# A change to a kernel

A Trainium2 kernel in raw Bass for eight cores. Each change is traced through the code before it is run; then its result is given, and at the end why.

## The inputs

From the reference program:

~~~python
kernel_name = 'mk_seq_preln_d1_jaxref_2048_a7bc33'
def setup_inputs(seed: int = 0):
    np.random.seed(seed)
    _w = jnp.asarray
    def _L0_attn_setup():
        import jax, jax.numpy as jnp
        import numpy as np
        import math
        B, T, D = (2, 2048, 2048)
        H, G, DQ, DV = (16, 4, 128, 128)
        REP = H // G
        ROPE_THETA = 10000.0
        def _rope(x):
            t = x.shape[2]
            inv_freq = 1.0 / ROPE_THETA ** (jnp.arange(0, DQ, 2, dtype=jnp.float32) / DQ)
            freqs = jnp.arange(t, dtype=jnp.float32)[:, None] * inv_freq[None, :]
            freqs = jnp.repeat(freqs, 2, axis=-1)
            cos, sin = (jnp.cos(freqs), jnp.sin(freqs))
            x2 = x.reshape(*x.shape[:-1], DQ // 2, 2)
            rot = jnp.stack([-x2[..., 1], x2[..., 0]], axis=-1).reshape(x.shape)
            return x * cos + rot * sin
        def _alibi(t):
            slopes = 2.0 ** (-jnp.arange(1, H + 1, dtype=jnp.float32) * 8.0 / H)
            pos = jnp.arange(t, dtype=jnp.float32)
            diff = jnp.abs(pos[:, None] - pos[None, :])
            return -diff[None, :, :] * slopes[:, None, None]
        key = jax.random.key(seed)
        ks = jax.random.split(key, 5)
        s = 0.02
        return {'hidden_states': jax.random.normal(ks[0], (B, T, D), jnp.float32), 'Wq': jax.random.normal(ks[1], (D, H * DQ), jnp.float32) * s, 'Wk': jax.random.normal(ks[2], (D, G * DQ), jnp.float32) * s, 'Wv': jax.random.normal(ks[3], (D, G * DV), jnp.float32) * s, 'Wo': jax.random.normal(ks[4], (H * DV, D), jnp.float32) * s, 'bo': jnp.zeros((D,), jnp.float32)}
    _L0_attn_in = _L0_attn_setup()
    def _L0_ffn_setup():
        import jax, jax.numpy as jnp
        import numpy as np
        GROUP_SIZE = 64
        def ternary_quant(w_fp32, g=GROUP_SIZE):
            w = w_fp32.astype(jnp.bfloat16)
            w_g = w.reshape(-1, g)
            scale = jnp.clip(jnp.mean(jnp.abs(w_g), axis=-1, keepdims=True), 1e-08, None)
            q = jnp.clip(jnp.round(w_g / scale), -1, 1)
            w_hat = (q * scale).reshape(w.shape)
            return w + jax.lax.stop_gradient(w_hat - w)
        def rms_norm(x):
            eps = jnp.finfo(x.dtype).eps.astype(jnp.float32)
            xf = x.astype(jnp.float32)
            inv = jax.lax.rsqrt(jnp.mean(xf * xf, axis=-1, keepdims=True) + eps)
            return (xf * inv).astype(x.dtype)
        key = jax.random.key(seed)
        k1, k2, k3 = jax.random.split(key, 3)
        B, S, D = (2, 2048, 2048)
        H = 4 * D
        x = jax.random.normal(k1, (B, S, D), dtype=jnp.float32).astype(jnp.bfloat16)
        w_gate_up = jax.random.normal(k2, (2 * H, D), dtype=jnp.float32) * 0.02
        w_proj = jax.random.normal(k3, (D, H), dtype=jnp.float32) * 0.02
        return {'x': x, 'w_gate_up': w_gate_up, 'w_proj': w_proj}
    _L0_ffn_in = _L0_ffn_setup()
    _d = {
        "L0_attn_hidden_states": _L0_attn_in["hidden_states"],
        "L0_attn_Wq": _L0_attn_in["Wq"],
        "L0_attn_Wk": _L0_attn_in["Wk"],
        "L0_attn_Wv": _L0_attn_in["Wv"],
        "L0_attn_Wo": _L0_attn_in["Wo"],
        "L0_attn_bo": _L0_attn_in["bo"],
        "L0_ffn_w_gate_up": _L0_ffn_in["w_gate_up"],
        "L0_ffn_w_proj": _L0_ffn_in["w_proj"],
    }
    _x0 = _d["L0_attn_hidden_states"]
    _d["L0_attn_hidden_states"] = jax.random.normal(jax.random.fold_in(jax.random.key(seed), 1), (2, 4096, 2048), dtype=_x0.dtype)
    del _x0
    return _d
~~~

## The kernel

This version passes the check below. Parts that the changes do not touch are left out, as marked.

~~~python
import numpy as np
import ml_dtypes
from contextlib import ExitStack
import concourse.bass as bass
import concourse.mybir as mybir
F32 = mybir.dt.float32
BF16 = mybir.dt.bfloat16
AF = mybir.ActivationFunctionType
ALU = mybir.AluOpType
AX = mybir.AxisListType
BF = ml_dtypes.bfloat16
SOFTCAP = 30.0
ROPE_THETA = 10000.0
LN_EPS = 1e-5
RMS_EPS = float(np.finfo(np.float32).eps)
SCALE_MIN = float(np.float32(BF(1e-8)))
T, D, H, G, HFF = 4096, 2048, 16, 4, 8192
DC = D // 128
NT, NCH = T // 128, T // 512
ORDER = (2, 0, 3, 4, 1, 5, 6, 7)
NSTEP = 144
NSLOT = 8
OWN = 128 * NSLOT
GW = G * 128
REP = H // G
# ... lines 26 to 28 left out
NBLK = NB1 + DC * 4
BASE = 16512
KB = 1024
CS = 1.0 / (SOFTCAP * float(np.sqrt(128.0)))
SLOPES = [float(np.float32(2.0) ** np.float32(-(h + 1) * 8.0 / H)) for h in range(H)]
def tiles_of(lane):
    return [lane + 4 * k for k in range(8)] + [t for t in range(NT) if t % 4 != lane]
def quad(b):
    return (b, 8 + 3 * b, 9 + 3 * b, 10 + 3 * b)
def wo_dc(n):
    return n if n < DC else 2 * DC - 1 - n
def wo_slot(n):
    return n % 6 if n < DC else (wo_slot(2 * DC - 1 - n) if n < DC + 6 else wo_slot(n - 6))
def wo_loaded(n):
    return n < DC or n >= DC + 6
def wo_count(n):
    return sum(1 for k in range(n + 1) if wo_loaded(k) and wo_slot(k) == wo_slot(n))
GROUPS = ([(blk, tc) for tc in range(2) for blk in range(4)]
          + [(blk, tc) for blk in range(4, NB1) for tc in range(2)])
def done(blk):
    if blk < 4:
        return 5 + blk
    return 2 * blk + 2 if blk < NB1 else 2 * NB1 + blk - NB1 + 1
def gate_count(blk, tc):
    return blk + 1 + tc if blk >= 4 else 2 * tc + blk // 2 + 1
def up_count(blk, tc):
    return blk + tc if blk >= 5 else 2 * tc + blk // 2 + 1
def chunk_items(ci, kinds):
    return [(kind, ci, i) for kind in kinds for i in range(4)]
ITEMS = (chunk_items(0, "TK") + chunk_items(1, "TK") + chunk_items(0, "V") + chunk_items(1, "V")
         + [("Q", 1, h) for h in range(H)] + chunk_items(2, "TKV") + chunk_items(3, "TKV")
         + chunk_items(4, "TKV") + [("Q", 4, h) for h in range(H)]
         + chunk_items(5, "TKV") + chunk_items(6, "TKV") + chunk_items(7, "TKV"))
NPRE = 28
NFRONT = 4
SHARE = [4, 4, 4, 12]
for n_items, n_steps in ((12, 7), (40, 28), (12, 20), (12, 24)):
    SHARE += [n_items * (i + 1) // n_steps - n_items * i // n_steps for i in range(n_steps)]
SHARE += [0] * (NSTEP - len(SHARE))
STEPS = [(k, g, b) for k in range(NSLOT) for g in range(G) for b in range(k + 1)]
def place(item):
    return ITEMS.index(item)
def ended(item):
    return sum(1 for it in ITEMS[:place(item) + 1] if it[0] != "T")
def roped(item):
    return sum(1 for it in ITEMS[:place(item)] if it[0] in "KQ")
def valued(item):
    return sum(1 for it in ITEMS[:place(item)] if it[0] == "V")
def queried(item):
    return sum(1 for it in ITEMS[:place(item)] if it[0] == "Q")
def first_bank(item):
    return sum(2 if it[0] == "T" else 1 for it in ITEMS[:place(item)])
BANK_USE = [(it, j) for it in ITEMS for j in range(2 if it[0] == "T" else 1)]
def step_items(n):
    first = NPRE + sum(SHARE[:n])
    return ITEMS[first:first + SHARE[n]]
def diagonals(w):
    return sum(1 for v in range(w + 1) if STEPS[v // 2][0] == STEPS[v // 2][2])
def half_items(w):
    items = step_items(w // 2)
    cut = (len(items) + 1) // 2
    return items[cut:] if w % 2 else items[:cut]
def last_rotation(ci):
    return ("Q", ci, H - 1) if ci in (1, 4) else ("K", ci, 3)
def bf16_parts(v):
    v = np.asarray(v, dtype=np.float32)
    hi = v.astype(BF)
    r = v - hi.astype(np.float32)
    mid = r.astype(BF)
    return [hi, mid, (r - mid.astype(np.float32)).astype(BF)]
def x_slot(n):
    return n % 4 if n < 8 else n % 2
def x_count(n):
    return sum(1 for m in range(n + 1) if x_slot(m) == x_slot(n))
def x_before(n):
    return max([m for m in range(n) if x_slot(m) == x_slot(n)], default=-1)
def host_inputs(ins):
# ... lines 106 to 115 left out
    wo = np.asarray(ins["Wo"], dtype=np.float32).reshape(H, 128, 128, DC)
# ... lines 117 to 131 left out
    for c in range(8):
# ... lines 133 to 147 left out
        in_maps.append(dict(
            x_all=xs, wq=wqt, wk=wkt, wv=wvt,
            wo=wot, bo_fm=bo_fm, wt=wt,
            cos_fm=cos_fm, sin_fm=sin_fm,
            ident=np.eye(128, dtype=BF), ones_sq=np.ones((128, 128), dtype=BF),
            blk4=np.kron(np.eye(32, dtype=np.float32), np.ones((4, 4), dtype=np.float32)).astype(BF),
            x_ofm=np.ascontiguousarray(
                xs[:OWN, :].T.reshape(128, DC, OWN).transpose(1, 0, 2)).reshape(D, OWN),
            biask=biask, biasq=biasq, causal=(dist <= 0).astype(BF),
        ))
    return in_maps
def assemble(results):
    out = np.empty((2, T, D), dtype=np.float32)
    for c in range(8):
        b, lane = c // 4, c % 4
        qall = (np.array(tiles_of(lane)[:NSLOT])[:, None] * 128 + np.arange(128)[None, :]).reshape(-1)
        out[b, qall, :] = results[c]["out_fm"].reshape(DC, 128, OWN).transpose(2, 1, 0).reshape(OWN, D)
    return out
SEMS = ("const wk0 wk1 wk2 wk3 wv atab tab xt0 xt1 xt2 xt3 wq0 wq1 wq2 bns bna half vareps rstd lnout ltp levac proj rope vevac "
        "qk tanh expo mask pv cevac dcopy recip ctx "
        "wo0 wo1 wo2 wo3 wo4 wo5 xin0 xin1 xin2 xin3 womm wores x1copy x1sq x1stat s2small s2rs ln2 x1store "
        "raw0 raw1 raw2 raw3 wpart wtot wsc wabs wsgn wmask wmul wq grp gate up sq sqmm "
        "r2small r2ln r2rs x1ld0 x1ld1 oscale oadd out0 out1").split()
class Prog:
    pass
def build():
    nc = bass.Bass("TRN2", target_bir_lowering=False)
    P = Prog()
    P.nc = nc
    top = ExitStack()
    EI, EO = "ExternalInput", "ExternalOutput"
    ap = {}
    for n_, sh, dt_, kd in [
        ("x_all", [T, D], F32, EI),
        ("wq", [H * 128, DC * 128], F32, EI), ("wk", [G * 128, D], F32, EI),
        ("wv", [128, DC * GW], F32, EI), ("wo", [H * 128, D], F32, EI),
        ("bo_fm", [128, DC], F32, EI),
        ("wt", [NBLK * 128, 2048], F32, EI), ("x_ofm", [D, OWN], F32, EI),
        ("cos_fm", [128, T], F32, EI), ("sin_fm", [128, T], F32, EI),
        ("ident", [128, 128], BF16, EI), ("ones_sq", [128, 128], BF16, EI), ("blk4", [128, 128], BF16, EI),
        ("biask", [128, 1024], BF16, EI), ("biasq", [128, H * 128], BF16, EI), ("causal", [128, 512], BF16, EI),
        ("out_fm", [D, OWN], F32, EO),
        ("x1s", [D, OWN], F32, "Internal"),
    ]:
        ap[n_] = nc.dram_tensor(n_, sh, dt_, kind=kd).ap()
    P.ap = ap
    P.s = {s: top.enter_context(nc.semaphore(s)) for s in SEMS}
    P.pq = top.enter_context(nc.psum_tensor("pq4", [128, 2048], F32))
    P.p4 = top.enter_context(nc.psum_tensor("pf4t", [128, 512], F32))
    P.p5 = top.enter_context(nc.psum_tensor("pf5t", [128, 512], F32))
    P.p6 = top.enter_context(nc.psum_tensor("pf6t", [128, 512], F32))
    P.p7 = top.enter_context(nc.psum_tensor("pf7t", [128, 512], F32))
    b = {}
    P.b = b
    def at(off, name, shape, dtype):
        b[name] = nc.alloc_sbuf_tensor_at(name, shape, dtype, offset=BASE + off)
        size = shape[1] * (4 if dtype == F32 else 2)
        end = off + (size + 31) // 32 * 32
        assert BASE + end <= 229344, name
        return end
# ... lines 208 to 269 left out
    for i in range(4):
        o = at(o, f"aw{i}", [128, 2048], BF16)
    o = at(o, "hn", [128, NH2 * OWN], BF16)
    o = at(9 * KB, "rbc", [128, OWN], F32)
    for i in (0, 1):
        o = at(o, f"x1l{i}", [128, OWN], F32)
        o = at(o, f"obuf{i}", [128, 512], F32)
    block = top.enter_context(nc.Block())
    block.tensor(lambda e: pe_program(e, P))
    block.scalar(lambda e: act_program(e, P))
    block.vector(lambda e: dve_program(e, P))
    block.gpsimd(lambda e: pool_program(e, P))
    block.sync(lambda e: sp_program(e, P))
    top.close()
    return nc
def pf(P, i, tw=512):
    if i < 4:
        return P.pq[:, i * 512: i * 512 + tw]
    return (P.p4, P.p5, P.p6, P.p7)[i - 4][:, 0:tw]
def own(P, name, dc, tc):
    return P.b[name][:, dc * OWN + tc * 512: dc * OWN + tc * 512 + 512]
def key_tile(P, g, st):
    o = (st // 4) * 2048 + g * 512 + (st % 4) * 128
    return P.b["kfm"][:, o:o + 128]
def value_tile(P, st):
    o = (7 - st // 4) * 2048 + (st % 4) * 512
    return P.b["vtm"][:, o:o + 512]
def q_cols(P, k, g):
    o = k * 2048 + g * 512
    return P.b["qctx"][:, o:o + 512]
def ctx_half(P, hc, tc):
    return P.b["qctx"][:, tc * 8192:(tc + 1) * 8192].rearrange("p (k f) -> p k f", f=2048)[:, :, hc * 128:hc * 128 + 128]
def lnfm(P, ci):
    return P.b["lnfm1" if ci == 0 else "lnfm0"]
def probs(P, w, i):
    return P.b[f"pr{w % 4}"][:, i * 512:(i + 1) * 512]
def chunk(P, k, c):
    return P.b[f"aw{k % 4}"][:, c * 128:(c + 1) * 128]
def sum_bank(P, k):
    return pf(P, (6 if k < 4 else 4) + k % 2)
def pe_program(e, P):
    s, b, pq = P.s, P.b, P.pq
    ident, ones = b["ident_sb"], b["ones_sq_sb"]
    e.wait_ge(s["const"], 64)
    def wait_bank(u):
        if u >= 2:
            (kind, ci, i), j = BANK_USE[u - 2]
            if kind == "T":
                e.wait_ge(s["levac"], 2 * (4 * ci + i) + j + 1)
            elif kind == "V":
                e.wait_ge(s["vevac"], valued((kind, ci, i)) + 1)
            else:
                e.wait_ge(s["rope"], 4 * roped((kind, ci, i)) + 3)
    def project(item):
        kind, ci, i = item
        u = first_bank(item)
        ln = lnfm(P, ci)
        if kind == "T":
            n = 4 * ci + i
            e.wait_ge(s["lnout"], n + 1)
            for j in range(2):
                wait_bank(u + j)
                tp = pf(P, 6 + (u + j) % 2).bitcast(BF16)
                for c in range(8):
                    m = e.transpose(tp[:, c * 128:(c + 1) * 128],
                                    b[f"ln1tm{n % 2}"][:, (8 * j + c) * 128:(8 * j + c + 1) * 128], ident[:])
                m.then_inc(s["ltp"], 1)
            return
        bank = pf(P, 6 + u % 2)
        wait_bank(u)
        if kind == "Q":
            n = queried(item)
            e.wait_ge(s[f"wq{n % 3}"], 16 * (n // 3 + 1))
            for dc in range(DC):
                m = e.matmul(bank, b[f"wqh{n % 3}"][:, dc * 128:(dc + 1) * 128], ln[:, dc * 512:(dc + 1) * 512],
                             start=(dc == 0), stop=(dc == DC - 1))
        elif kind == "K":
            if i == 0:
                e.wait_ge(s["levac"], 8 * ci + 8)
            if ci == 0:
                e.wait_ge(s[f"wk{i}"], 16)
            for dc in range(DC):
                m = e.matmul(bank, b["wkb"][:, i * D + dc * 128: i * D + dc * 128 + 128],
                             ln[:, dc * 512:(dc + 1) * 512], start=(dc == 0), stop=(dc == DC - 1))
        else:
            if ci == 0 and i == 0:
                e.wait_ge(s["wv"], 16)
            for dc in range(DC):
                m = e.matmul(bank, ln[:, dc * 512 + i * 128: dc * 512 + i * 128 + 128],
                             b["wvb"][:, dc * GW:(dc + 1) * GW], start=(dc == 0), stop=(dc == DC - 1))
        m.then_inc(s["proj"], 1)
    def scores(w):
        n, half = divmod(w, 2)
        k, g, bq = STEPS[n]
        if w >= 2:
            e.wait_ge(s["tanh"], w - 1)
        else:
            e.wait_ge(s["atab"], 48)
        for j in range(2):
            r = 32 * (2 * half + j)
            e.matmul(pf(P, 2 * half + j), b["biask_sb"][r:r + 32, (k - bq) * 128:(k - bq + 1) * 128],
                     b["biasq_sb"][r:r + 32, g * 512:(g + 1) * 512], start=True, stop=False)
        e.wait_ge(s["rope"], 4 * roped(("Q", 4 if k >= 4 else 1, 4 * g + 3)) + 4)
        last = max(ORDER.index(st // 4) for st in quad(bq))
        e.wait_ge(s["rope"], 4 * roped(("K", last, g)) + 4)
        for j in range(2):
            m = e.matmul(pf(P, 2 * half + j), key_tile(P, g, quad(bq)[2 * half + j]), q_cols(P, k, g),
                         start=False, stop=True)
        m.then_inc(s["qk"], 1)
    def weighted(w):
        n, half = divmod(w, 2)
        k, g, bq = STEPS[n]
        if bq == k:
            e.wait_ge(s["mask"], diagonals(w))
        else:
            e.wait_ge(s["expo"], w + 1)
        if bq == 0 and half == 0 and n:
            e.wait_ge(s["cevac"], 4 * k + g)
            e.wait_ge(s["dcopy"], 4 * k + g)
        last = max(ORDER.index(st // 4) for st in quad(bq))
        e.wait_ge(s["vevac"], valued(("V", last, 3)) + 1)
        first, end = bq == 0 and half == 0, bq == k and half == 1
        for j in range(2):
            e.matmul(P.p4[:], value_tile(P, quad(bq)[2 * half + j])[:, g * 128:(g + 1) * 128], probs(P, w, j),
                     start=first and j == 0, stop=end and j == 1)
        for j in range(2):
            m = e.matmul(P.p5[:], ones[:], probs(P, w, j), start=first and j == 0, stop=end and j == 1)
        m.then_inc(s["pv"], 1)
    for item in ITEMS[:NPRE]:
        project(item)
    scores(0)
    scores(1)
    for w in range(2 * NSTEP):
        if w < 2 * NFRONT and w % 2 == 0:
            for item in step_items(w // 2):
                project(item)
        if w + 2 < 2 * NSTEP:
            scores(w + 2)
        if w >= 2 * NFRONT:
            for item in half_items(w):
                project(item)
        if w:
            weighted(w - 1)
    weighted(2 * NSTEP - 1)
    e.wait_ge(s["ctx"], 32)
    def block_sum(k):
        e.wait_ge(s["wabs"], k + 1)
        if k == 4:
            e.wait_ge(s["s2small"], 2)
        if k >= 2:
            e.wait_ge(s["wsc"], 2 * (k - 2) + 1)
        for c in range(4):
            m = e.matmul(sum_bank(P, k), b["blk4_sb"][:], b[f"aw{k % 4}"][:, c * 512:(c + 1) * 512],
                         start=(c == 0), stop=(c == 3))
        m.then_inc(s["wtot"], 1)
    def ln2_stat(n):
        tc, dc = divmod(n, DC)
        e.wait_ge(s["x1copy"], n + 1)
        if n == DC:
            e.wait_ge(s["wsc"], 8)
        e.matmul(pf(P, 4 + 2 * tc), b["ones_sq_sb"][:], b[f"x1b{n % 2}"][:], start=(dc == 0), stop=(dc == DC - 1))
        e.wait_ge(s["x1sq"], n + 1)
        e.matmul(pf(P, 5 + 2 * tc), b["ones_sq_sb"][:], b[f"x1q{n % 2}"][:], start=(dc == 0), stop=(dc == DC - 1)
                 ).then_inc(s["x1stat"], 1)
    for n in range(2 * DC):
        tc = n // DC
        wo = b[f"wob{wo_slot(n)}"]
        e.wait_ge(s[f"wo{wo_slot(n)}"], 16 * wo_count(n))
        if n >= 4:
            e.wait_ge(s["wores"], n - 3)
        for hc in range(H):
            m = e.matmul(pf(P, n % 4), wo[:, hc * 128:(hc + 1) * 128], ctx_half(P, hc, tc),
                         start=(hc == 0), stop=(hc == H - 1))
        m.then_inc(s["womm"], 1)
        if n in (5, 8, 11, 14):
            block_sum((n - 5) // 3)
        if n >= 2:
            ln2_stat(n - 2)
    def square_sum(hc):
        e.wait_ge(s["sq"], hc + 1)
        if hc == 0:
            e.wait_ge(s["s2small"], 6)
        for tc in range(2):
            m = e.matmul(pf(P, 6 + tc), b["ones_sq_sb"][:], b[f"sq{hc % 2}"][:, tc * 512: tc * 512 + 512],
                         start=(hc == 0), stop=(hc == NH2 - 1))
        m.then_inc(s["sqmm"], 1)
    for g, (blk, tc) in enumerate(GROUPS):
        if tc == 0 or blk < 4:
            e.wait_ge(s["wq"], blk + 1)
        if g < 4:
            e.wait_ge(s["wores"], 29 + g)
        else:
            pb, pt = GROUPS[g - 4]
            if pb % 2:
                e.wait_ge(s["up"], up_count(pb, pt))
            else:
                e.wait_ge(s["gate"], gate_count(pb, pt))
        for c in range(DC):
            if g == 0 or g == 4:
                e.wait_ge(s["ln2"], 32 * tc + 2 * c + 2)
            m = e.matmul(pf(P, g % 4), chunk(P, blk, c), own(P, "ln2x", c, tc), start=(c == 0), stop=(c == DC - 1))
            if c == (12 if blk < 4 else 4) and tc == 1 and blk >= 1:
                block_sum(blk + 3)
            if c == 8:
# ... lines 474 to 479 left out
    for k in range(NB1, NBLK):
# ... lines 481 to 489 left out
        for c in range(16):
            hc = 16 * sb + c
            for tc in range(2):
                if db == 0 and c == 15:
                    e.wait_ge(s["up"], up_count(2 * hc + 1, tc))
                m = e.matmul(pf(P, 2 * (db % 2) + tc), chunk(P, k, c), own(P, "hn", hc, tc),
                             start=(hc == 0), stop=(hc == NH2 - 1))
# ... lines 497 to 501 left out
def act_program(e, P):
    s, b = P.s, P.b
    def project(item):
        kind, ci, i = item
        u = first_bank(item)
        if kind == "T":
            n = 4 * ci + i
            if i == 0 and ci >= 2:
                e.wait_ge(s["proj"], ended(item))
            for j in range(2):
                e.wait_ge(s["ltp"], 2 * n + j + 1)
                e.copy(out=lnfm(P, ci)[:].rearrange("p (dc n) -> p dc n", n=512)
                       [:, 8 * j:8 * j + 8, i * 128:(i + 1) * 128],
                       in_=pf(P, 6 + (u + j) % 2).bitcast(BF16).rearrange("p (k n) -> p k n", n=128)
                       ).then_inc(s["levac"], 1)
        elif kind == "V":
            e.wait_ge(s["proj"], ended(item))
            e.activation(out=value_tile(P, 4 * ORDER[ci] + i), in_=pf(P, 6 + u % 2), func=AF.Copy
                         ).then_inc(s["vevac"], 1)
    def leave(n):
        k, g, bq = STEPS[n]
        e.wait_ge(s["pv"], 2 * n + 2)
        e.activation(out=q_cols(P, k, g), in_=P.p4[:], func=AF.Copy).then_inc(s["cevac"], 1)
        if n >= 1:
            e.wait_ge(s["ctx"], 4 * k + g)
        e.activation(out=b["dsb"][:], in_=P.p5[:], func=AF.Copy).then_inc(s["dcopy"], 1)
    for item in ITEMS[:NPRE]:
        project(item)
    def expo(w):
        e.wait_ge(s["tanh"], w + 1)
        if w >= 4:
            e.wait_ge(s["pv"], w - 3)
        e.activation(out=b[f"pr{w % 4}"][:], in_=b[f"u{w % 2}"][:], func=AF.Exp, scale=SOFTCAP).then_inc(s["expo"], 1)
# ... lines 535 to 557 left out
    leave(NSTEP - 1)
    e.wait_ge(s["ctx"], 32)
    def weight_parts(k):
        e.wait_ge(s[f"raw{k % 4}"], 16 * (k // 4 + 1))
        if k >= 4:
            e.wait_ge(s["grp"], done(k - 4))
        e.activation(out=b[f"aw{k % 4}"][:], in_=b[f"raw{k % 4}"][:], func=AF.Abs).then_inc(s["wabs"], 1)
        e.wait_ge(s["wabs"], k + 1)
        e.activation(out=b[f"raw{k % 4}"][:], in_=b[f"raw{k % 4}"][:], func=AF.Sign).then_inc(s["wsgn"], 1)
    def half_rstd(tc):
        e.wait_ge(s["s2small"], 4 * tc + 4)
        e.activation(out=b["smr"][:], in_=b["smv"][:], func=AF.Ln).then_inc(s["s2rs"], 1)
        e.wait_ge(s["s2rs"], 2 * tc + 1)
        e.activation(out=b["smr"][:], in_=b["smr"][:], func=AF.Exp, scale=-0.5).then_inc(s["s2rs"], 1)
    def square(hc):
        e.wait_ge(s["up"], up_count(2 * hc + 1, 1))
        if hc >= 2:
            e.wait_ge(s["sqmm"], hc - 1)
        e.activation(out=b[f"sq{hc % 2}"][:], in_=b["hn"][:, hc * OWN:(hc + 1) * OWN], func=AF.Square
                     ).then_inc(s["sq"], 1)
    for n in range(2 * DC):
        tc = n // DC
        x1 = own(P, "x1", wo_dc(n), tc)
        e.wait_ge(s["wores"], n + 1)
        if n >= 2:
            e.wait_ge(s["x1stat"], n - 1)
        e.activation(out=b[f"x1b{n % 2}"][:], in_=x1, func=AF.Copy).then_inc(s["x1copy"], 1)
        e.activation(out=b[f"x1q{n % 2}"][:], in_=x1, func=AF.Square).then_inc(s["x1sq"], 1)
        if n in (3, 6, 9, 12):
            weight_parts(n // 3 - 1)
        if n == 18:
            half_rstd(0)
    half_rstd(1)
    for g, (blk, tc) in enumerate(GROUPS):
        if blk % 2 == 0:
            hc = blk // 2
            e.wait_ge(s["grp"], g + 1)
            if hc == 12 and tc == 0:
                e.wait_ge(s["ln2"], 4 * DC)
                e.wait_ge(s["x1store"], 32 * DC)
            e.activation(out=own(P, "hn", hc, tc), in_=pf(P, g % 4), func=AF.Silu).then_inc(s["gate"], 1)
        if tc == 1:
            weight_parts(blk + 4)
            if blk % 2 == 0 and blk >= 2:
                square(blk // 2 - 1)
    for k in range(NB1, NBLK):
# ... lines 604 to 614 left out
def dve_program(e, P):
    s, b = P.s, P.b
    def group_scales(k):
        e.wait_ge(s["wtot"], k + 1)
        e.reduce_sum(b[f"wpart{k % 2}"][:].unsqueeze(2), sum_bank(P, k).rearrange("p (c j) -> p j c", c=4), axis=AX.X
                     ).then_inc(s["wpart"], 1)
        e.wait_ge(s["wpart"], k + 1)
        e.tensor_scalar(b[f"wsc{k % 4}"][:], b[f"wpart{k % 2}"][:], 1.0 / 64, SCALE_MIN, ALU.mult, ALU.max
                        ).then_inc(s["wsc"], 1)
        e.wait_ge(s["wsc"], 2 * k + 1)
        e.tensor_scalar(b[f"wth{k % 4}"][:], b[f"wsc{k % 4}"][:], 0.5, None, ALU.mult).then_inc(s["wsc"], 1)
    def ternary(k):
        a3 = b[f"aw{k % 4}"][:].rearrange("p (c j) -> p c j", c=16)
        e.wait_ge(s["wsc"], 2 * k + 2)
        e.wait_ge(s["wabs"], k + 1)
        e.tensor_tensor(a3, a3, b[f"wth{k % 4}"][:].unsqueeze(1).broadcast_to([128, 16, 128]), ALU.is_gt
                        ).then_inc(s["wmask"], 1)
        e.wait_ge(s["wmask"], k + 1)
        e.tensor_tensor(a3, a3, b[f"wsc{k % 4}"][:].unsqueeze(1).broadcast_to([128, 16, 128]), ALU.mult
                        ).then_inc(s["wmul"], 1)
        e.wait_ge(s["wmul"], k + 1)
        e.wait_ge(s["wsgn"], k + 1)
        e.tensor_mul(b[f"aw{k % 4}"][:], b[f"aw{k % 4}"][:], b[f"raw{k % 4}"][:]).then_inc(s["wq"], 1)
    def x_stats(n):
        x, st, mv = b[f"xt{x_slot(n)}"], b[f"bst{n % 2}"], b[f"mv{n % 4}"]
        e.wait_ge(s[f"xt{x_slot(n)}"], 16 * x_count(n))
        if n >= 2:
            e.wait_ge(s["bna"], n - 1)
        if n >= 4:
            e.wait_ge(s["lnout"], n - 3)
        for c in range(4):
            e.bn_stats(st[:, 6 * c:6 * c + 6], x[:, 512 * c:512 * c + 512]).then_inc(s["bns"], 1)
        e.wait_ge(s["bns"], 4 * n + 4)
        e.bn_aggr(mv[:], st[:]).then_inc(s["bna"], 1)
    def x_normal(n):
        e.wait_ge(s["rstd"], n + 1)
        if n >= 2:
            e.wait_ge(s["ltp"], 2 * (n - 2) + 2)
        e.tensor_scalar(b[f"ln1tm{n % 2}"][:], b[f"xt{x_slot(n)}"][:], b[f"mv{n % 4}"][:, 0:1], b[f"rs{n % 4}"][:],
                        ALU.subtract, ALU.mult).then_inc(s["lnout"], 1)
    def project(item):
        kind, ci, i = item
        if kind == "T":
            n = 4 * ci + i
            if n + 2 < NT:
                x_normal(n + 2)
            if n + 3 < NT:
                x_stats(n + 3)
            return
        if kind == "V":
            return
        r = roped(item)
        c = ORDER[ci]
        cos, sin = b["cos"], b["sin"]
        ps = pf(P, 6 + first_bank(item) % 2)
        if kind == "K" and i == 0:
            e.wait_ge(s["tab"], 32 * (ci + 1))
        e.wait_ge(s["proj"], ended(item))
        if r:
            e.wait_ge(s["rope"], 4 * r)
        e.tensor_tensor(b["rt1"][:], ps, cos[:], ALU.mult).then_inc(s["rope"], 1)
        e.tensor_tensor(b["rt2"][0:64, :], ps[64:128, :], sin[64:128, :], ALU.mult).then_inc(s["rope"], 1)
        e.tensor_tensor(b["rt2"][64:128, :], ps[0:64, :], sin[0:64, :], ALU.mult).then_inc(s["rope"], 1)
        e.wait_ge(s["rope"], 4 * r + 3)
        if kind == "K":
            o = c * 2048 + i * 512
            e.tensor_tensor(b["kfm"][:, o:o + 512], b["rt1"][:], b["rt2"][:], ALU.add).then_inc(s["rope"], 1)
        else:
            q4 = (b["qctx"][:, c * 8192:(c + 1) * 8192].rearrange("p (k f) -> p k f", f=2048)
                  [:, :, i * 128:(i + 1) * 128])
            e.tensor_tensor(q4, b["rt1"][:].rearrange("p (k n) -> p k n", n=128),
                            b["rt2"][:].rearrange("p (k n) -> p k n", n=128), ALU.add).then_inc(s["rope"], 1)
    def masked(w):
        pr = b[f"pr{w % 4}"][:].rearrange("p (t h q) -> p t h q", t=2, h=4)
        ca = b["causal_sb"][:, w % 2 * 256: w % 2 * 256 + 256].rearrange("p (t q) -> p t q", t=2)
        e.wait_ge(s["expo"], w + 1)
        e.tensor_tensor(pr, pr, ca.unsqueeze(2).broadcast_to([128, 2, 4, 128]), ALU.mult).then_inc(s["mask"], 1)
    def divide(n):
        k, g, bq = STEPS[n]
        e.wait_ge(s["dcopy"], 4 * k + g + 1)
        e.reciprocal(b["dsb"][:], b["dsb"][:]).then_inc(s["recip"], 1)
        e.wait_ge(s["recip"], 4 * k + g + 1)
        e.tensor_tensor(q_cols(P, k, g), q_cols(P, k, g), b["dsb"][:], ALU.mult).then_inc(s["ctx"], 1)
    x_stats(0)
    x_normal(0)
    x_stats(1)
    x_normal(1)
    x_stats(2)
    for item in ITEMS[:NPRE]:
        project(item)
    e.wait_ge(s["atab"], 48)
    for n in range(NSTEP):
        k, g, bq = STEPS[n]
        if n < NFRONT:
            if n >= 2:
                divide(n - 2)
            for item in step_items(n):
                project(item)
        for w in (2 * n, 2 * n + 1):
            if n >= NFRONT:
                for item in half_items(w):
                    project(item)
            if bq == k:
                masked(w)
        if n >= NFRONT and STEPS[n - 1][2] == 0:
            divide(n - 2)
    divide(NSTEP - 1)
    def half_moments(tc):
        k = 4 * tc
        e.wait_ge(s["x1stat"], DC * (tc + 1))
        if tc:
            e.wait_ge(s["ln2"], 2 * DC)
        e.tensor_scalar(b["smm"][:], pf(P, 4 + 2 * tc), 1.0 / D, None, ALU.mult).then_inc(s["s2small"], 1)
        e.tensor_scalar(b["smv"][:], pf(P, 5 + 2 * tc), 1.0 / D, LN_EPS, ALU.mult, ALU.add).then_inc(s["s2small"], 1)
        e.wait_ge(s["s2small"], k + 1)
        e.tensor_mul(b["smr"][:], b["smm"][:], b["smm"][:]).then_inc(s["s2small"], 1)
        e.wait_ge(s["s2small"], k + 3)
        e.tensor_sub(b["smv"][:], b["smv"][:], b["smr"][:]).then_inc(s["s2small"], 1)
    def normalize(tc, dc):
        i = DC * tc + dc
        e.wait_ge(s["s2rs"], 2 * tc + 2)
        if i >= 2:
            e.wait_ge(s["ln2"], 2 * i - 2)
        e.tensor_tensor(b[f"tmpw{i % 2}"][:], own(P, "x1", dc, tc), b["smm"][:], ALU.subtract).then_inc(s["ln2"], 1)
        e.wait_ge(s["ln2"], 2 * i + 1)
        e.tensor_tensor(own(P, "ln2x", dc, tc), b[f"tmpw{i % 2}"][:], b["smr"][:], ALU.mult).then_inc(s["ln2"], 1)
    for n in range(2 * DC):
        dc, tc = wo_dc(n), n // DC
        if n < DC and n % 4 == 0:
            e.wait_ge(s[f"xin{n // 4}"], 16)
        e.wait_ge(s["womm"], n + 1)
        x1 = own(P, "x1", dc, tc)
        e.scalar_tensor_tensor(x1, pf(P, n % 4), b["bo_fm_sb"][:, dc:dc + 1], x1, ALU.add, ALU.add
                               ).then_inc(s["wores"], 1)
        if n in (6, 9, 12, 15):
            group_scales(n // 3 - 2)
        if n in (7, 10, 13, 16):
            ternary(n // 3 - 2)
        if n == 18:
            half_moments(0)
        if n >= 20:
            normalize(0, n - 20)
    for dc in range(12, DC):
        normalize(0, dc)
    half_moments(1)
    for dc in range(DC):
        normalize(1, dc)
    def gated(blk, tc):
        h = own(P, "hn", blk // 2, tc)
        g = GROUPS.index((blk, tc))
        e.wait_ge(s["grp"], g + 1)
        e.wait_ge(s["gate"], gate_count(blk - 1, tc))
        e.tensor_mul(h, h, pf(P, g % 4)).then_inc(s["up"], 1)
    gated(1, 0)
    gated(3, 0)
    gated(1, 1)
    for k in range(4, NBLK + 4):
        if k < NBLK:
            group_scales(k)
            ternary(k)
        if k == 5:
            gated(3, 1)
        if 8 <= k < NB1 + 3 and k % 2 == 0:
            gated(k - 3, 0)
            gated(k - 3, 1)
        if k == NB1 + 5:
            e.wait_ge(s["sqmm"], NH2)
            e.wait_ge(s["grp"], done(NB1 - 1))
            for tc in range(2):
                e.tensor_scalar(b["rbc"][:, tc * 512: tc * 512 + 512], pf(P, 6 + tc), 1.0 / HFF, RMS_EPS,
                                ALU.mult, ALU.add).then_inc(s["r2small"], 1)
        if k >= NB1 + 6 and (k - NB1 - 6) % 4 == 0:
            db = (k - NB1 - 6) // 4
# ... lines 788 to 799 left out
def pool_program(e, P):
    s, b, ap = P.s, P.b, P.ap
    def load_wq(n):
        h = n % H
        if n >= 3:
            e.wait_ge(s["proj"], ended([it for it in ITEMS if it[0] == "Q"][n - 3]))
        e.dma_start(out=b[f"wqh{n % 3}"][:], in_=ap["wq"][h * 128:(h + 1) * 128, :]).then_inc(s[f"wq{n % 3}"], 16)
    def x_rstd(n):
        e.wait_ge(s["bna"], n + 1)
        if n >= 4:
            e.wait_ge(s["lnout"], n - 3)
        e.tensor_scalar(b[f"rs{n % 4}"][:], b[f"mv{n % 4}"][:, 1:2], LN_EPS, None, ALU.add).then_inc(s["vareps"], 1)
        e.wait_ge(s["vareps"], n + 1)
        e.tensor_tensor(b[f"rs{n % 4}"][:], b[f"rs{n % 4}"][:], b["mhalf"][:], ALU.pow).then_inc(s["rstd"], 1)
    e.memset(b["mhalf"][:], -0.5).then_inc(s["half"], 1)
    e.wait_ge(s["half"], 1)
    def load_wk(g):
        e.dma_start(out=b["wkb"][:, g * D:(g + 1) * D], in_=ap["wk"][g * 128:(g + 1) * 128, :]
                    ).then_inc(s[f"wk{g}"], 16)
# ... lines 819 to 825 left out
    for item in ITEMS:
        kind, ci, i = item
        if kind == "T" and 4 * ci + i + 3 < NT:
            x_rstd(4 * ci + i + 3)
            if ci == 0 and i == 1:
                e.dma_start(out=b["wvb"][:], in_=ap["wv"]).then_inc(s["wv"], 16)
            if ci == 0 and i >= 1:
                load_wq(i - 1)
        if kind == "Q" and 1 <= queried(item) < 2 * H - 2:
            load_wq(queried(item) + 2)
    def load_wo(n):
        if n >= 6:
            e.wait_ge(s["womm"], n - 5)
        dc = wo_dc(n)
        e.dma_start(out=b[f"wob{wo_slot(n)}"][:], in_=ap["wo"][dc * 128:(dc + 1) * 128, :]
                    ).then_inc(s[f"wo{wo_slot(n)}"], 16)
    def load_block(k):
        if k >= 4:
            e.wait_ge(s["wq"], k - 3)
        e.dma_start(out=b[f"raw{k % 4}"][:], in_=ap["wt"][k * 128:(k + 1) * 128, :]).then_inc(s[f"raw{k % 4}"], 16)
    e.wait_ge(s["proj"], ended(ITEMS[-1]))
    for n in range(4):
        load_wo(n)
    e.wait_ge(s["ctx"], 32)
    load_block(0)
    load_wo(4)
    load_block(1)
    load_wo(5)
    load_block(2)
    for n in range(6, 2 * DC):
        if wo_loaded(n):
            load_wo(n)
        if n == 8:
            load_block(3)
        if n in (12, 14, 17, 20):
            load_block({12: 4, 14: 5, 17: 6, 20: 7}[n])
    for k in range(8, NBLK):
        load_block(k)
def sp_program(e, P):
    s, b, ap = P.s, P.b, P.ap
    def load_x(n):
        if x_before(n) >= 0:
            e.wait_ge(s["lnout"], x_before(n) + 1)
        o = 512 * ORDER[n // 4] + 128 * (n % 4)
        e.dma_start(out=b[f"xt{x_slot(n)}"][:], in_=ap["x_all"][o:o + 128, :]).then_inc(s[f"xt{x_slot(n)}"], 16)
    def load_tables(ci):
        c = ORDER[ci]
        if ci:
            e.wait_ge(s["rope"], 4 * roped(last_rotation(ci - 1)) + 4)
        for n_ in ("cos", "sin"):
            e.dma_start(out=b[n_][:], in_=ap[n_ + "_fm"][:, c * 512:(c + 1) * 512]).then_inc(s["tab"], 16)
    for n in range(4):
        load_x(n)
    for src, dst in [("ident", "ident_sb"), ("blk4", "blk4_sb"), ("ones_sq", "ones_sq_sb"), ("bo_fm", "bo_fm_sb")]:
        e.dma_start(out=b[dst][:], in_=ap[src]).then_inc(s["const"], 16)
    load_tables(0)
    e.wait_ge(s["wk2"], 16)
    for n in range(4, 8):
        load_x(n)
    for src in ("biask", "biasq", "causal"):
        e.dma_start(out=b[src + "_sb"][:], in_=ap[src]).then_inc(s["atab"], 16)
    load_tables(1)
    for n in range(8, NT):
        load_x(n)
        if n % 4 == 3:
            load_tables(n // 4)
    def store_out(db, tc):
        n = 2 * db + tc
        e.wait_ge(s["oadd"], n + 1)
        e.dma_start(out=ap["out_fm"][db * 128:(db + 1) * 128, tc * 512: tc * 512 + 512], in_=b[f"obuf{n % 2}"][:]
                    ).then_inc(s[f"out{n % 2}"], 16)
    e.wait_ge(s["ctx"], 32)
    for i in range(4):
        e.dma_start(out=b["x1"][:].rearrange("p (dc n) -> p dc n", n=OWN)[:, 4 * i:4 * i + 4, :],
                    in_=ap["x_ofm"][512 * i:512 * i + 512, :].rearrange("(dc p) n -> p dc n", p=128)
                    ).then_inc(s[f"xin{i}"], 16)
    for n in range(2 * DC):
        dc, tc = wo_dc(n), n // DC
        e.wait_ge(s["wores"], n + 1)
        e.dma_start(out=ap["x1s"][dc * 128:(dc + 1) * 128, tc * 512: tc * 512 + 512], in_=own(P, "x1", dc, tc)
                    ).then_inc(s["x1store"], 16)
    e.wait_ge(s["x1store"], 32 * DC)
    e.wait_ge(s["grp"], done(NB1 - 1))
    for db in range(DC):
        if db >= 2:
            e.wait_ge(s["oadd"], 2 * (db - 1))
        e.dma_start(out=b[f"x1l{db % 2}"][:], in_=ap["x1s"][db * 128:(db + 1) * 128, :]
                    ).then_inc(s[f"x1ld{db % 2}"], 16)
        if db >= 1:
            for tc in range(2):
                store_out(db - 1, tc)
    for tc in range(2):
        store_out(DC - 1, tc)
    e.wait_ge(s["out0"], 256)
    e.wait_ge(s["out1"], 256)
# ... lines 921 to 938 left out
~~~

## The check

Each version is built for the chip and then run in the instruction-level simulator with its race detector on. The run must end, and the outputs must be finite and agree with the reference within bounds. A version can fail by a data race, a semaphore race, a deadlock, NaN or inf, wrong values, a read of memory that it has not written, or a refusal by the build. The simulator fills memory that was never written with NaN and refuses most reads of bytes that still belong to an earlier tile.

## Change 1, to the kernel above

~~~diff
--- before.py
+++ after.py
@@ -66,6 +66,11 @@
     SHARE += [n_items * (i + 1) // n_steps - n_items * i // n_steps for i in range(n_steps)]
 SHARE += [0] * (NSTEP - len(SHARE))
 STEPS = [(k, g, b) for k in range(NSLOT) for g in range(G) for b in range(k + 1)]
+WFIRST = 176
+WBESIDE = 14
+def wo_quarter(w):
+    i = w - WFIRST
+    return divmod(i // 2, 4) if i >= 0 and i % 2 == 0 and i // 2 < 4 * WBESIDE else None
 def place(item):
     return ITEMS.index(item)
 def ended(item):
@@ -168,6 +173,10 @@
         "wo0 wo1 wo2 wo3 wo4 wo5 xin0 xin1 xin2 xin3 womm wores x1copy x1sq x1stat s2small s2rs ln2 x1store "
         "raw0 raw1 raw2 raw3 wpart wtot wsc wabs wsgn wmask wmul wq grp gate up sq sqmm "
         "r2small r2ln r2rs x1ld0 x1ld1 oscale oadd out0 out1").split()
+def unit_stats(u):
+    if u < 8:
+        return (2 * u, 2 * u + 1)
+    return (2 * u - 2, 2 * u - 1) if u >= 9 else ()
 class Prog:
     pass
 def build():
@@ -288,6 +297,9 @@
     return (P.p4, P.p5, P.p6, P.p7)[i - 4][:, 0:tw]
 def own(P, name, dc, tc):
     return P.b[name][:, dc * OWN + tc * 512: dc * OWN + tc * 512 + 512]
+def x1_tile(P, dc, tc):
+    o = tc * 512 * DC + dc * 512
+    return P.b["x1"][:, o:o + 512]
 def key_tile(P, g, st):
     o = (st // 4) * 2048 + g * 512 + (st % 4) * 128
     return P.b["kfm"][:, o:o + 128]
@@ -358,6 +370,21 @@
                 m = e.matmul(bank, ln[:, dc * 512 + i * 128: dc * 512 + i * 128 + 128],
                              b["wvb"][:, dc * GW:(dc + 1) * GW], start=(dc == 0), stop=(dc == DC - 1))
         m.then_inc(s["proj"], 1)
+    def wo_part(n, q):
+        u = len(BANK_USE) + n
+        if q == 0:
+            e.wait_ge(s[f"wo{wo_slot(n)}"], 16 * wo_count(n))
+            if n < 2:
+                wait_bank(u)
+            else:
+                e.wait_ge(s["wores"], n - 1)
+            if n == 0:
+                e.wait_ge(s["ctx"], 16)
+        for hc in range(4 * q, 4 * q + 4):
+            m = e.matmul(pf(P, 6 + u % 2), b[f"wob{wo_slot(n)}"][:, hc * 128:(hc + 1) * 128], ctx_half(P, hc, 0),
+                         start=(hc == 0), stop=(hc == H - 1))
+        if q == 3:
+            m.then_inc(s["womm"], 1)
     def scores(w):
         n, half = divmod(w, 2)
         k, g, bq = STEPS[n]
@@ -408,14 +435,19 @@
         if w >= 2 * NFRONT:
             for item in half_items(w):
                 project(item)
+        if wo_quarter(w):
+            wo_part(*wo_quarter(w))
         if w:
             weighted(w - 1)
     weighted(2 * NSTEP - 1)
+    for n in range(WBESIDE, DC):
+        for q in range(4):
+            wo_part(n, q)
     e.wait_ge(s["ctx"], 32)
     def block_sum(k):
         e.wait_ge(s["wabs"], k + 1)
         if k == 4:
-            e.wait_ge(s["s2small"], 2)
+            e.wait_ge(s["s2small"], 6)
         if k >= 2:
             e.wait_ge(s["wsc"], 2 * (k - 2) + 1)
         for c in range(4):
@@ -423,32 +455,34 @@
                          start=(c == 0), stop=(c == 3))
         m.then_inc(s["wtot"], 1)
     def ln2_stat(n):
-        tc, dc = divmod(n, DC)
+        dc = n % DC
         e.wait_ge(s["x1copy"], n + 1)
         if n == DC:
-            e.wait_ge(s["wsc"], 8)
-        e.matmul(pf(P, 4 + 2 * tc), b["ones_sq_sb"][:], b[f"x1b{n % 2}"][:], start=(dc == 0), stop=(dc == DC - 1))
+            e.wait_ge(s["s2small"], 2)
+        e.matmul(pf(P, 4), b["ones_sq_sb"][:], b[f"x1b{n % 2}"][:], start=(dc == 0), stop=(dc == DC - 1))
         e.wait_ge(s["x1sq"], n + 1)
-        e.matmul(pf(P, 5 + 2 * tc), b["ones_sq_sb"][:], b[f"x1q{n % 2}"][:], start=(dc == 0), stop=(dc == DC - 1)
+        e.matmul(pf(P, 5), b["ones_sq_sb"][:], b[f"x1q{n % 2}"][:], start=(dc == 0), stop=(dc == DC - 1)
                  ).then_inc(s["x1stat"], 1)
-    for n in range(2 * DC):
-        tc = n // DC
+    for n in range(DC, 2 * DC):
+        u = n - DC
         wo = b[f"wob{wo_slot(n)}"]
         e.wait_ge(s[f"wo{wo_slot(n)}"], 16 * wo_count(n))
-        if n >= 4:
+        if u >= 4:
             e.wait_ge(s["wores"], n - 3)
         for hc in range(H):
-            m = e.matmul(pf(P, n % 4), wo[:, hc * 128:(hc + 1) * 128], ctx_half(P, hc, tc),
+            m = e.matmul(pf(P, n % 4), wo[:, hc * 128:(hc + 1) * 128], ctx_half(P, hc, 1),
                          start=(hc == 0), stop=(hc == H - 1))
         m.then_inc(s["womm"], 1)
-        if n in (5, 8, 11, 14):
-            block_sum((n - 5) // 3)
-        if n >= 2:
-            ln2_stat(n - 2)
+        if u in (4, 6, 8, 11):
+            if u == 4:
+                e.wait_ge(s["wores"], DC)
+            block_sum((4, 6, 8, 11).index(u))
+        for j in unit_stats(u):
+            ln2_stat(j)
     def square_sum(hc):
         e.wait_ge(s["sq"], hc + 1)
         if hc == 0:
-            e.wait_ge(s["s2small"], 6)
+            e.wait_ge(s["wsc"], 8)
         for tc in range(2):
             m = e.matmul(pf(P, 6 + tc), b["ones_sq_sb"][:], b[f"sq{hc % 2}"][:, tc * 512: tc * 512 + 512],
                          start=(hc == 0), stop=(hc == NH2 - 1))
@@ -575,18 +609,22 @@
             e.wait_ge(s["sqmm"], hc - 1)
         e.activation(out=b[f"sq{hc % 2}"][:], in_=b["hn"][:, hc * OWN:(hc + 1) * OWN], func=AF.Square
                      ).then_inc(s["sq"], 1)
-    for n in range(2 * DC):
-        tc = n // DC
-        x1 = own(P, "x1", wo_dc(n), tc)
+    def residual_parts(n):
+        x1 = x1_tile(P, wo_dc(n), n // DC)
         e.wait_ge(s["wores"], n + 1)
         if n >= 2:
             e.wait_ge(s["x1stat"], n - 1)
         e.activation(out=b[f"x1b{n % 2}"][:], in_=x1, func=AF.Copy).then_inc(s["x1copy"], 1)
         e.activation(out=b[f"x1q{n % 2}"][:], in_=x1, func=AF.Square).then_inc(s["x1sq"], 1)
-        if n in (3, 6, 9, 12):
-            weight_parts(n // 3 - 1)
-        if n == 18:
+    for u in range(DC):
+        for j in unit_stats(u):
+            residual_parts(j)
+        if u in (2, 4, 6, 9):
+            weight_parts((2, 4, 6, 9).index(u))
+        if u == 8:
             half_rstd(0)
+    residual_parts(30)
+    residual_parts(31)
     half_rstd(1)
     for g, (blk, tc) in enumerate(GROUPS):
         if blk % 2 == 0:
@@ -695,6 +733,14 @@
         e.reciprocal(b["dsb"][:], b["dsb"][:]).then_inc(s["recip"], 1)
         e.wait_ge(s["recip"], 4 * k + g + 1)
         e.tensor_tensor(q_cols(P, k, g), q_cols(P, k, g), b["dsb"][:], ALU.mult).then_inc(s["ctx"], 1)
+    def residual(n):
+        dc, tc = wo_dc(n), n // DC
+        if n % 4 == 0:
+            e.wait_ge(s[f"xin{dc // 4}"], 16 * (tc + 1))
+        e.wait_ge(s["womm"], n + 1)
+        x1 = x1_tile(P, dc, tc)
+        bank = pf(P, n % 4) if tc else pf(P, 6 + (len(BANK_USE) + n) % 2)
+        e.scalar_tensor_tensor(x1, bank, b["bo_fm_sb"][:, dc:dc + 1], x1, ALU.add, ALU.add).then_inc(s["wores"], 1)
     x_stats(0)
     x_normal(0)
     x_stats(1)
@@ -716,16 +762,20 @@
                     project(item)
             if bq == k:
                 masked(w)
+            if wo_quarter(w - 2) and wo_quarter(w - 2)[1] == 3:
+                residual(wo_quarter(w - 2)[0])
         if n >= NFRONT and STEPS[n - 1][2] == 0:
             divide(n - 2)
     divide(NSTEP - 1)
+    for n in range(WBESIDE, DC):
+        residual(n)
     def half_moments(tc):
         k = 4 * tc
         e.wait_ge(s["x1stat"], DC * (tc + 1))
         if tc:
             e.wait_ge(s["ln2"], 2 * DC)
-        e.tensor_scalar(b["smm"][:], pf(P, 4 + 2 * tc), 1.0 / D, None, ALU.mult).then_inc(s["s2small"], 1)
-        e.tensor_scalar(b["smv"][:], pf(P, 5 + 2 * tc), 1.0 / D, LN_EPS, ALU.mult, ALU.add).then_inc(s["s2small"], 1)
+        e.tensor_scalar(b["smm"][:], pf(P, 4), 1.0 / D, None, ALU.mult).then_inc(s["s2small"], 1)
+        e.tensor_scalar(b["smv"][:], pf(P, 5), 1.0 / D, LN_EPS, ALU.mult, ALU.add).then_inc(s["s2small"], 1)
         e.wait_ge(s["s2small"], k + 1)
         e.tensor_mul(b["smr"][:], b["smm"][:], b["smm"][:]).then_inc(s["s2small"], 1)
         e.wait_ge(s["s2small"], k + 3)
@@ -735,26 +785,21 @@
         e.wait_ge(s["s2rs"], 2 * tc + 2)
         if i >= 2:
             e.wait_ge(s["ln2"], 2 * i - 2)
-        e.tensor_tensor(b[f"tmpw{i % 2}"][:], own(P, "x1", dc, tc), b["smm"][:], ALU.subtract).then_inc(s["ln2"], 1)
+        e.tensor_tensor(b[f"tmpw{i % 2}"][:], x1_tile(P, dc, tc), b["smm"][:], ALU.subtract).then_inc(s["ln2"], 1)
         e.wait_ge(s["ln2"], 2 * i + 1)
         e.tensor_tensor(own(P, "ln2x", dc, tc), b[f"tmpw{i % 2}"][:], b["smr"][:], ALU.mult).then_inc(s["ln2"], 1)
-    for n in range(2 * DC):
-        dc, tc = wo_dc(n), n // DC
-        if n < DC and n % 4 == 0:
-            e.wait_ge(s[f"xin{n // 4}"], 16)
-        e.wait_ge(s["womm"], n + 1)
-        x1 = own(P, "x1", dc, tc)
-        e.scalar_tensor_tensor(x1, pf(P, n % 4), b["bo_fm_sb"][:, dc:dc + 1], x1, ALU.add, ALU.add
-                               ).then_inc(s["wores"], 1)
-        if n in (6, 9, 12, 15):
-            group_scales(n // 3 - 2)
-        if n in (7, 10, 13, 16):
-            ternary(n // 3 - 2)
-        if n == 18:
+    for u in range(DC):
+        residual(DC + u)
+        if u in (5, 7, 9, 12):
+            group_scales((5, 7, 9, 12).index(u))
+        if u in (5, 7, 10, 13):
+            ternary((5, 7, 10, 13).index(u))
+        if u == 8:
             half_moments(0)
-        if n >= 20:
-            normalize(0, n - 20)
-    for dc in range(12, DC):
+        if u in (11, 12, 14, 15):
+            normalize(0, 2 * (11, 12, 14, 15).index(u))
+            normalize(0, 2 * (11, 12, 14, 15).index(u) + 1)
+    for dc in range(8, DC):
         normalize(0, dc)
     half_moments(1)
     for dc in range(DC):
@@ -844,21 +889,17 @@
             e.wait_ge(s["wq"], k - 3)
         e.dma_start(out=b[f"raw{k % 4}"][:], in_=ap["wt"][k * 128:(k + 1) * 128, :]).then_inc(s[f"raw{k % 4}"], 16)
     e.wait_ge(s["proj"], ended(ITEMS[-1]))
-    for n in range(4):
+    for n in range(DC):
         load_wo(n)
     e.wait_ge(s["ctx"], 32)
-    load_block(0)
-    load_wo(4)
-    load_block(1)
-    load_wo(5)
-    load_block(2)
-    for n in range(6, 2 * DC):
-        if wo_loaded(n):
-            load_wo(n)
-        if n == 8:
+    for k in range(3):
+        load_block(k)
+    for n in range(DC + 6, 2 * DC):
+        load_wo(n)
+        if n == DC + 6:
             load_block(3)
-        if n in (12, 14, 17, 20):
-            load_block({12: 4, 14: 5, 17: 6, 20: 7}[n])
+        if n in (24, 26, 29, 31):
+            load_block({24: 4, 26: 5, 29: 6, 31: 7}[n])
     for k in range(8, NBLK):
         load_block(k)
 def sp_program(e, P):
@@ -894,16 +935,26 @@
         e.wait_ge(s["oadd"], n + 1)
         e.dma_start(out=ap["out_fm"][db * 128:(db + 1) * 128, tc * 512: tc * 512 + 512], in_=b[f"obuf{n % 2}"][:]
                     ).then_inc(s[f"out{n % 2}"], 16)
-    e.wait_ge(s["ctx"], 32)
-    for i in range(4):
-        e.dma_start(out=b["x1"][:].rearrange("p (dc n) -> p dc n", n=OWN)[:, 4 * i:4 * i + 4, :],
-                    in_=ap["x_ofm"][512 * i:512 * i + 512, :].rearrange("(dc p) n -> p dc n", p=128)
+    def load_residual(i, tc):
+        o = tc * 512 * DC + i * 2048
+        e.dma_start(out=b["x1"][:, o:o + 2048].rearrange("p (dc n) -> p dc n", n=512),
+                    in_=ap["x_ofm"][512 * i:512 * i + 512, tc * 512:tc * 512 + 512].rearrange("(dc p) n -> p dc n", p=128)
                     ).then_inc(s[f"xin{i}"], 16)
-    for n in range(2 * DC):
+    def store_residual(n):
         dc, tc = wo_dc(n), n // DC
         e.wait_ge(s["wores"], n + 1)
-        e.dma_start(out=ap["x1s"][dc * 128:(dc + 1) * 128, tc * 512: tc * 512 + 512], in_=own(P, "x1", dc, tc)
+        e.dma_start(out=ap["x1s"][dc * 128:(dc + 1) * 128, tc * 512: tc * 512 + 512], in_=x1_tile(P, dc, tc)
                     ).then_inc(s["x1store"], 16)
+    e.wait_ge(s["proj"], ended(ITEMS[-1]))
+    for i in range(4):
+        load_residual(i, 0)
+    for n in range(WBESIDE - 1):
+        store_residual(n)
+    e.wait_ge(s["ctx"], 32)
+    for i in (3, 2, 1, 0):
+        load_residual(i, 1)
+    for n in range(WBESIDE - 1, 2 * DC):
+        store_residual(n)
     e.wait_ge(s["x1store"], 32 * DC)
     e.wait_ge(s["grp"], done(NB1 - 1))
     for db in range(DC):
~~~

### Trace

1. The diff in order.
- `wo_quarter(w)`: spreads 14 Wo output tiles in quarters over even w from 176.
- `unit_stats(u)`: statistics per unit.
- `x1_tile`: x1 laid out half by half, 512 columns per tile.
- PE `wo_part`: banks 6 and 7; waits on `wo*`, `wores`, `ctx`; increments `womm`.
- PE attention loop calls it; tiles 14 and 15 follow the loop.
- `block_sum`, `ln2_stat`, `square_sum`: banks 4 and 5 serve both halves, with new `s2small` and `wsc` waits.
- PE second half: n = 16..31 in banks 0 to 3.
- ACT: `residual_parts`, with `weight_parts` and `half_rstd` moved.
- DVE: `residual(n)`, called in the attention loop, after it, and in the second half; `group_scales`, `ternary` and `normalize` moved.
- Pool: `load_wo` for 0..15 before `ctx` 32, weight blocks after.
- SP: x1 loaded in halves, stored in two parts.

2. Range of the PE calls. `i // 2 < 4 * WBESIDE` gives i//2 = 0..55.
- w = 176 gives (0, 0), a non-empty tuple and so true; w = 182 gives (0, 3).
- w = 230 has i = 54, giving (6, 3).
- The last is i = 110, w = 286, giving (13, 3).
The PE loop runs to `2 * NSTEP - 1` = 287, so tiles 0..13 are all issued there, and `range(WBESIDE, DC)` adds 14 and 15. `womm` therefore reaches 16 for the half.

3. Are banks 6 and 7 free at w = 176? SHARE has 4 + 7 + 28 + 20 + 24 = 83 used entries, so the last projection is at step 82, w = 165. BANK_USE has 128 + 32 = 160 entries, so u = 160 + n and the bank is 6 + n % 2. For n = 0 and 1, `wait_bank(u)` looks at entries 158 and 159, V items 2 and 3 of chunk 7, and waits for their `vevac`. For n >= 2, `e.wait_ge(s["wores"], n - 1)` means n - 1 residuals. With residuals in order that is residual n - 2, the previous reader of the bank.

4. Is the context ready? `ctx_half(P, hc, 0)` reads qctx columns 0..8191, k = 0..3, hence 16 groups. `e.wait_ge(s["ctx"], 16)` covers all their divisions.

5. Do the DVE calls cover the same tiles? In the loop, `if wo_quarter(w - 2) and wo_quarter(w - 2)[1] == 3:` runs `residual` two half-steps after the closing quarter.
- Tile 0 closes at w = 182; residual(0) is at w = 184.
- Tile 6 closes at 230; residual(6) is at 232.
- Tile 12 closes at 278; residual(12) is at 280.
- Tile 13 closes at 286; residual(13) would be at w = 288.
DVE's loop is `for n in range(NSTEP)` with w in `(2 * n, 2 * n + 1)`, so w ends at 287. There w - 2 = 285 is odd and yields None; w = 286 gives 284, which is (13, 2). residual(13) is not reached.

6. Is residual(13) made elsewhere? After the loop come `divide(NSTEP - 1)` and `for n in range(WBESIDE, DC): residual(n)`, that is 14 and 15. The later loop does `residual(DC + u)`, that is 16..31. Tile 13 appears in none of them. `wores` is incremented only by `residual`, so its total is 13 + 2 + 16 = 31. DVE's code for these calls is printed; the omitted lines of dve_program come later, in the down projection.

7. How far does the machine get with one increment missing?
- PE `wo_part(14, 0)` waits `wores` 13, met by residuals 0..12.
- residual(14) waits `womm` 15 and brings `wores` to 14.
- `wo_part(15, 0)` waits 14 and so passes. It starts a new sum in bank 7 with start=True, and tile 13's unread sum is lost.
- residual(15) brings 15, residual(16) brings 16.
From there residual n leaves `wores` at n, so every later threshold is met one residual later than planned. Thus PE's u = 4 wait for 16 passes after residual(16), and n = 20's wait for 17 after residual(17). PE has already issued n = 16..19 without `wores` waits. These pass with stronger ordering.

8. The last threshold. ACT's `residual_parts(31)` executes `e.wait_ge(s["wores"], n + 1)`, which is 32. The count stops at 31. `x1copy` and `x1sq` then lack their 32nd increments, so `ln2_stat(31)` cannot complete and `x1stat` stays below 32. DVE's `half_moments(1)` waits `DC * (tc + 1)` = 32 on `x1stat` and stands still. SP's `store_residual(31)` also waits for 32, as does PE's `wores` wait of 29 + 3 at g = 3. No remaining instruction can raise `wores`.

9. Could anything stop sooner? The xin waits: n = 0, 4, 8, 12 wait 16 on xin0..3. The second loads are issued only after `ctx` 32, which DVE raises after residual(12). n = 16, 20, 24, 28 have dc = 15, 11, 7, 3 and wait 32 on xin3, 2, 1, 0, matching `for i in (3, 2, 1, 0)`. No increment of the second round can meet the first round's waits.

10. A cycle in the attention loop? residual(n) at DVE w = 184 + 8n needs PE's loop trip 182 + 8n. That trip's `scores` waits for tanh of 182 + 8n, and its weighted predecessors need masks already issued by DVE. `wo_part(n, 0)` needs residual(n - 2), at DVE w = 168 + 8n, behind PE's 176 + 8n. Neither points forward, as far as the printed part of ACT's loop shows.

11. Bank sharing in the second half. `ln2_stat(16)` waits `s2small` 2, after both reads of banks 4 and 5 by `half_moments(0)`. `block_sum(0)` in bank 6 follows `wores` 16, hence residuals 14 and 15. `square_sum` waits `wsc` 8, past the reads of blocks 0..3. These close.

12. Early writes into x1 (first half) and wob4, wob5 before `ctx` 32 depend on the SBUF layout, which is left out of build; whether those bytes are still in use cannot be judged from the printed lines. Some ACT, host_inputs and pool_program lines are also left out.

13. Weighing. The missing residual(13) occurs on every schedule and leaves `wores` at 31 against waits for 32 on ACT, PE and SP, so the run should stop without ending. Tile 13's lost values would be wrong, but no output comparison is reached. An overlay race from step 12 is only possible. A hang is forecast.

Verdict before the run: it deadlocks (chance of passing: 2 in 100).

### Result

The version deadlocked.

~~~text
DeadlockException: Deadlock detected!
simulate(): machine quiescent with 5 timeline(s) still parked — deadlock:
  Core 0: SP is stuck at I-23970 (EventSemaphore, just before kernel.py:946): wores (Sem146) is 31 and must be >= 32. Everything found on this core that adds to it has run; DVE I-19770 (TensorScalarPtr, kernel.py:743) is the last in program order.
  Core 0: ACT is stuck at I-17116 (EventSemaphore, just before kernel.py:617): wores (Sem146) is 31 and must be >= 32. Everything found on this core that adds to it has run; DVE I-19770 (TensorScalarPtr, kernel.py:743) is the last in program order.
  Core 0: PE is stuck at I-6966 (EventSemaphore, just before kernel.py:462): x1copy (Sem147) is 31 and must be >= 32. ACT I-17118 (Activation, kernel.py:617) would add 1, but comes 2 instructions after I-17116, where ACT is stuck.
  Core 0: PL is stuck at I-23437 (EventSemaphore, just before kernel.py:890): wq (Sem165) is 4 and must be >= 5. DVE I-19931 (TensorTensor, kernel.py:675) would add 1, but comes 110 instructions after I-19821, where DVE is stuck; 187 more instructions would add to it.
  Core 0: DVE is stuck at I-19821 (EventSemaphore, just before kernel.py:777): x1stat (Sem149) is 31 and must be >= 32. PE I-6969 (Matmult, kernel.py:464) would add 1, but comes 3 instructions after I-6966, where PE is stuck.
~~~

## Trying a fix

Step 6 found the fault: residual(13) is never called. It is why `wores` is 31 for SP and ACT, then `x1copy` is 31 for PE and `x1stat` 31 for DVE; PL waits behind DVE at `wq` 4. The loop after `divide(NSTEP - 1)` must begin one tile earlier.

~~~diff
--- before.py
+++ after.py
@@ -768,5 +768,5 @@
             divide(n - 2)
     divide(NSTEP - 1)
-    for n in range(WBESIDE, DC):
+    for n in range(WBESIDE - 1, DC):
         residual(n)
     def half_moments(tc):
~~~

The attention loop makes residuals 0..12 and the patched loop 13, 14 and 15, so `wores` reaches 32. Then `wo_part(15, 0)`, waiting for 14, follows the read of tile 13 in bank 7. Residual(13) needs `womm` 14, issued at w = 286, so no cycle arises. SP already splits its stores at 13. The left-out layout and the code behind the hang remain the risk, though the stopped run reported no race. Chance of passing: 90 in 100.

The patched version passed the check.

The pass confirms that the skipped tile was the fault, and the patch cures it: `residual(13)` now runs, so tile 13 is added too. The patched version was not run on a chip. It gives up tile 13's residual beside attention, since it follows `divide(NSTEP - 1)`. "must begin one tile earlier" is too strong: a separate `residual(13)` call before that loop would do as well. The printed code shows no other skipped tile.

## Why change 1 failed

A call delayed behind its producer needs as many trips after the producer's last one, or a tail that picks up what the loop missed. Before the change no such gap could open: PE and DVE both walked `for n in range(2 * DC)`, with one residual for each tile.

A chip would hang too: the Trainium skill's page on debugging hangs lists an unsatisfiable semaphore wait as a cause, and the failing code contains no 32nd increment.

The trace in hindsight. Steps 5 and 6 decided it, and step 8 named the waits at which ACT, SP and DVE stood. Step 3 is false where it says "the last projection is at step 82, w = 165". The step is right, but its share is 12 * 24 // 24 - 12 * 23 // 24 = 12 - 11 = 1 item, and `cut` = 1 places it at w = 164. The conclusion, before 176, stands. Step 12 rested on left-out layout lines; the patched version ran to its end with the early writes in place, and the check reported no race or wrong values. Step 10 left part of ACT's loop open, and both runs got past it.

To carry over. When a consumer call is delayed by a few loop trips relative to its producer, run the last producer trip by hand and check that the delayed call still falls inside the consumer's loop or in the tail after it, then total the semaphore's increments against its largest wait.
